# A change to a kernel

A Trainium2 kernel in raw Bass. Each change is traced through the code before it is run; then its result is given, and at the end why.

## The inputs

From the reference program:

~~~python
kernel_name = 'mk_seq_postln_d1_jaxref_r4_b1a3d0'
~~~

The reference program's inputs, by name, type and shape:

~~~text
L0_attn_x: float32 [4, 2048, 256]
L0_attn_norm_w: float32 [256]
L0_attn_in_proj_w: float32 [1024, 256]
L0_attn_out_proj_w: float32 [256, 512]
L0_attn_conv_w_f: float32 [512, 1, 4]
L0_attn_conv_b_f: float32 [512]
L0_attn_xproj_w_f: float32 [48, 512]
L0_attn_dtproj_w_f: float32 [512, 16]
L0_attn_dtproj_b_f: float32 [512]
L0_attn_A_log_f: float32 [512, 16]
L0_attn_D_f: float32 [512]
L0_attn_conv_w_b: float32 [512, 1, 4]
L0_attn_conv_b_b: float32 [512]
L0_attn_xproj_w_b: float32 [48, 512]
L0_attn_dtproj_w_b: float32 [512, 16]
L0_attn_dtproj_b_b: float32 [512]
L0_attn_A_log_b: float32 [512, 16]
L0_attn_D_b: float32 [512]
L0_ffn_gate_w: float32 [10, 256]
L0_ffn_gate_b: float32 [10]
L0_ffn_expert_w: float32 [8, 256, 256]
L0_ffn_expert_b: float32 [8, 256]
~~~

## The kernel

This version passes the check below. Parts that the changes do not touch are left out, as marked.

~~~python
import concourse.bass as bass
from concourse import mybir
from contextlib import ExitStack
B, L, DM = 4, 2048, 256
DI, NS, TAPS, RANK = 512, 16, 4, 16
P = 128
T = 512
NCH = B * L // T
CPB = L // T
CT = DI // P
TT = T // P
KC = DM // P
HALO = TAPS - 1
SEG = T + 2
NE, NR = 8, 10
EPS = 1e-5
HUGE = 3.0e38
SERIES_A, SERIES_B, SERIES_C = 3 ** -0.5, -(3 ** 0.5) / 4, 13 / 16
LOG_MARGIN = 8e-8
ON_DVE = (12, 14)
RING = 4
XDBL = 8
LAG = 3
N_DVE, N_POOL = len(ON_DVE), NS - len(ON_DVE)
def before(n, on_dve):
    return sum((m in ON_DVE) == on_dve for m in range(n))
def wait(eng, sem, value):
    if not isinstance(value, int) or value > 0:
        eng.wait_ge(sem, value)
def hold(eng, sem, value, spare):
    eng.wait_ge(sem, value)
    eng.sem_inc(spare, 1)
def rank_of_backward(i):
    return (i & (NCH - CPB)) + (CPB - 1 - (i & (CPB - 1)))
def mamba_moe(nc, x, in_w, out_w, norm_w, conv_w, conv_b, xproj_w, dt_w, dt_b, a_log, d_skip,
              gate_w, gate_b, expert_w, expert_b, out):
    fp32, bf16 = mybir.dt.float32, mybir.dt.bfloat16
    ALU, ACT, AX = mybir.AluOpType, mybir.ActivationFunctionType, mybir.AxisListType
    y_dram = [nc.dram_tensor(f"y_dir{d}", [NCH, P, CT * T], fp32, kind="Internal").ap() for d in (0, 1)]
    z_dram = nc.dram_tensor("silu_z", [NCH, P, CT * T], fp32, kind="Internal").ap()
    x_chunk = x.rearrange("(c t p) e -> c p t e", t=TT, p=P)
    out_chunk = out.rearrange("(c t p) e -> c p t e", t=TT, p=P)
    ctx = ExitStack()
    with ctx:
        def sem(name):
            return ctx.enter_context(nc.semaphore(name))
        with ExitStack() as one:
            def sb(name, shape, dt=fp32):
                return one.enter_context(nc.sbuf_tensor(name, shape, dt))
            def pb(name, shape):
                return one.enter_context(nc.psum_tensor(name, shape, fp32))
# ... lines 52 to 151 left out
            SMALL = 13
            def last_column(d):
                return T if d == 0 else 1
            def carry_column(d):
                return 0 if d == 0 else SEG - 1
            def run(eng, unit):
                unit(0, 0, True)
                unit(0, 1, False)
                with eng.Fori(1, NCH) as i:
                    unit(i, 0, False)
                    unit(i, 1, False)
            block = one.enter_context(nc.Block())
            @block.sync
            def _(sp):
                sp.dma_start(w_norm[:, :], norm_w).then_inc(s_small, 16)
                sp.dma_start(w_in[:, :, :], in_w.rearrange("(k p) e -> p k e", p=P)).then_inc(s_small, 16)
                sp.dma_start(xb[:, :, :], x_chunk[0, :, :, :]).then_inc(x_loaded, 16)
                for d in (0, 1):
                    sp.dma_start(taps[:, d, :, :], conv_w[d]).then_inc(s_small, 16)
                    sp.dma_start(b_conv[:, d, :], conv_b[d]).then_inc(s_small, 16)
                    sp.dma_start(skip[:, d, :], d_skip[d]).then_inc(s_small, 16)
                    sp.dma_start(b_dt[:, d, :], dt_b[d]).then_inc(s_small, 16)
                    sp.dma_start(neg_a[:, d, :, :], a_log[d]).then_inc(s_small, 16)
                sp.dma_start(w_dt[:, :, :], dt_w.rearrange("d r e -> r d e")).then_inc(s_small, 16)
                sp.wait_ge(s_xpad, 1)
                for d in (0, 1):
                    w = xproj_w[d].rearrange("(t p) e -> p t e", p=P)
                    sp.dma_start(w_x[:, d, :, 0:RANK], w[:, :, 0:RANK]).then_inc(s_xproj, 16)
                    for q in (1, 2, 3):
                        sp.dma_start(w_x[:, d, :, 32 * q:32 * q + 32], w[:, :, RANK:RANK + 2 * NS]).then_inc(s_xproj, 16)
                sp.wait_ge(xT_ready, 2)
                sp.dma_start(xb[:, :, :], x_chunk[rank_of_backward(0), :, :, :]).then_inc(x_loaded, 16)
                def unit(i, d, first):
                    u = 2 * i + d
                    j = (i + 1) % NCH if isinstance(i, int) else (i + 1) & (NCH - 1)
                    hold(sp, xT_ready, 2 * (u + 1) + 2, spare)
                    sp.dma_start(xb[:, :, :], x_chunk[j if d == 0 else rank_of_backward(j), :, :, :]).then_inc(x_loaded, 16)
                    if not first:
                        hold(sp, y_taken, u, spare)
                        c = i if d == 1 else rank_of_backward(i - 1)
                        sp.dma_start(y_dram[1 - d][c, :, :], ys[:, :, :].rearrange("p t n -> p (t n)")).then_inc(y_stored, 16)
                    if d == 1:
                        hold(sp, sz_ready, i + 2, spare)
                        sp.dma_start(z_dram[j, :, :], sz[:, :, :].rearrange("p t n -> p (t n)")).then_inc(sz_stored, 16)
                sp.wait_ge(sz_ready, 1)
                sp.dma_start(z_dram[0, :, :], sz[:, :, :].rearrange("p t n -> p (t n)")).then_inc(sz_stored, 16)
                run(sp, unit)
                sp.wait_ge(y_taken, 2 * NCH)
                sp.dma_start(y_dram[1][rank_of_backward(NCH - 1), :, :], ys[:, :, :].rearrange("p t n -> p (t n)")).then_inc(y_stored, 16)
                sp.wait_ge(y_stored, 16 * 2 * NCH)
                sp.wait_ge(sz_stored, 16 * (NCH + 1))
                sp.wait_ge(x_loaded, 16 * (2 * NCH + 2))
            @block.tensor
            def _(pe):
                w = work
                def project(slot, p, d, j):
# ... lines 208 to 243 left out
                    if slot in (q + 1, q + 2):
                        for m in (2 * (slot - q) - 2, 2 * (slot - q) - 1):
# ... lines 246 to 252 left out
                            last.then_inc(pre_ready, 1)
                    if slot in (q + 3, q + 4, q + 5, q + 6) and d == 0:
                        m = slot - q - 3
                        if m < 2:
# ... lines 257 to 263 left out
                def reduce(u, m):
                    if m in ON_DVE:
                        pe.wait_ge(hc_dve, N_DVE * u + before(m, True) + 1)
                    else:
                        pe.wait_ge(hc_pool, N_POOL * u + before(m, False) + 1)
                    for t in range(CT):
                        last = nc.tensor.matmul(y_ps[:, t, :], ident[:, :], state[:, m % RING, t, 1:T + 1], start=False, stop=(m == NS - 1))
                    last.then_inc(reduced, 1)
                def unit(i, d, first):
                    u = 2 * i + d
                    for n in range(NS):
# ... lines 275 to 283 left out
                        nc.tensor.matmul(c_ps[:, :], row_sel[:, NS + n:NS + n + 1].to_broadcast([P, P]), parts[:, d, :],
                                         start=True, stop=True).then_inc(c_ready, 1)
                        if n < LAG and not first:
                            reduce(u - 1, NS - LAG + n)
                        if n == LAG:
# ... lines 289 to 303 left out
                for m in range(NS - LAG, NS):
                    reduce(2 * NCH - 1, m)
            @block.scalar
            def _(act):
                def normalise(p):
                    act.wait_ge(x_loaded, 16 * (p + 1))
                    wait(act, xn_done, p)
                    for t in range(TT):
                        last = nc.scalar.activation(junk[:, t, :], xb[:, t, :], ACT.Square, accum_out=sq[:, t:t + 1])
                    last.then_inc(sq_done, 1)
                def project(slot, p, d, j):
# ... lines 315 to 351 left out
                    if slot == q + 5:
                        act.wait_ge(series_ready, p + 1)
                        nc.scalar.activation(ebuf[:, :, :], ebuf[:, :, :], ACT.Ln, bias=1.0).then_inc(log_ready, 1)
                    if slot in (q + 4, q + 5, q + 6, q + 7) and d == 0:
                        for m in (slot - q - 4,):
                            act.wait_ge(z_ready, 4 * j + m + 1)
                            if m == 0:
                                wait(act, sz_stored, 16 * j)
                            nc.scalar.activation(sz[:, m, :], work[m % 2][:, :], ACT.Copy).then_inc(z_taken, 1)
                    if slot == q + 7 and d == 0:
                        act.wait_ge(z_taken, 4 * j + 4)
                        nc.scalar.activation(sz[:, :, :], sz[:, :, :], ACT.Silu).then_inc(sz_ready, 1)
                def unit(i, d, first):
                    u = 2 * i + d
                    for n in range(NS):
# ... lines 367 to 371 left out
                        last.then_inc(decay_ready, 1)
                        if not (isinstance(i, int) and i == 0):
                            if n in ON_DVE:
                                act.wait_ge(carry_dve, N_DVE * (u - 2) + before(n, True) + 1)
                            else:
                                act.wait_ge(carry_pool, N_POOL * (u - 2) + before(n, False) + 1)
                        if not (first and n < RING):
                            act.wait_ge(reduced, 16 * u + n - RING + 1)
                        nc.scalar.activation(state[:, n % RING, :, carry_column(d)], carry[:, d, n, :], ACT.Copy).then_inc(carry_in, 1)
                        if n == LAG and not first:
                            act.wait_ge(reduced, 16 * u)
                            wait(act, y_stored, 16 * (u - 1))
                            nc.scalar.activation(ys[:, :, :], y_ps[:, :, :], ACT.Copy).then_inc(y_taken, 1)
                        if n not in ON_DVE:
                            c = N_POOL * u + before(n, False)
                            act.wait_ge(c_ready, 16 * u + n + 1)
                            if not (first and before(n, False) < 2):
                                act.wait_ge(hc_pool, c - 1)
                            nc.scalar.activation(c_sb[:, before(n, False) % 2, :], c_ps[:, :], ACT.Copy).then_inc(c_copied, 1)
# ... lines 391 to 401 left out
                run(act, unit)
                act.wait_ge(reduced, 16 * 2 * NCH)
                act.wait_ge(y_stored, 16 * (2 * NCH - 1))
                nc.scalar.activation(ys[:, :, :], y_ps[:, :, :], ACT.Copy).then_inc(y_taken, 1)
            @block.vector
            def _(dve):
                def normalise(p):
                    dve.wait_ge(rstd_done, p + 1)
                    for t in range(TT):
                        last = nc.vector.tensor_scalar(xb[:, t, :], xb[:, t, :], rstd[:, t:t + 1], None, ALU.mult)
                    last.then_inc(xn_done, 1)
                def project(slot, p, d, j):
                    q = XDBL
                    if slot == 8:
                        dve.wait_ge(conv_ready, 4 * p + 4)
                        src, dst = (T, 0) if d == 0 else (0, T)
                        nc.vector.tensor_scalar(xi[:, d, :, dst:dst + HALO], xi[:, d, :, src:src + HALO],
                                                limits[:, 0, bass.ds(j, 1)], limits[:, 1, bass.ds(j, 1)], ALU.min, ALU.max).then_inc(halo_moved, 1)
                    if slot == q + 1:
                        dve.wait_ge(high_ready, p + 1)
                        nc.vector.tensor_tensor(out=part_f[64:128, :], in0=work[0][64:128, :], in1=parts[64:128, d, :], op=ALU.subtract).then_inc(rest_ready, 1)
                        dve.wait_ge(rest_ready, p + 1)
                        nc.vector.tensor_copy(parts[64:96, d, :], part_f[64:96, :])
                        nc.vector.tensor_copy(part_m[96:128, :], part_f[96:128, :]).then_inc(mid_ready, 1)
                        dve.wait_ge(mid_ready, p + 1)
                        nc.vector.tensor_tensor(out=parts[96:128, d, :], in0=part_f[96:128, :], in1=part_m[96:128, :], op=ALU.subtract).then_inc(split_done, 1)
                    if slot == q + 4:
                        dve.wait_ge(square_ready, p + 1)
                        nc.vector.scalar_tensor_tensor(out=series[:, :, :], in0=series[:, :, :], scalar=SERIES_C, in1=ebuf[:, :, :],
                                                       op0=ALU.add, op1=ALU.mult).then_inc(series_ready, 1)
                    if slot == q + 5:
                        dve.wait_ge(log_ready, p + 1)
                        nc.vector.scalar_tensor_tensor(out=ebuf[:, :, :], in0=ebuf[:, :, :], scalar=LOG_MARGIN, in1=series[:, :, :],
                                                       op0=ALU.add, op1=ALU.min).then_inc(soft_ready, 1)
                def unit(i, d, first):
                    u = 2 * i + d
                    for n in range(NS):
                        if n == 0:
                            dve.wait_ge(dx_ready, u + 1)
                        dve.wait_ge(b_ready, 16 * u + n + 1)
                        if not (first and n < RING):
                            dve.wait_ge(reduced, 16 * u + n - RING + 1)
                        nc.vector.tensor_tensor(out=state[:, n % RING, :, 1:T + 1], in0=dx[:, d, :, :],
                                                in1=b_ps[:, :].unsqueeze(1).to_broadcast([P, CT, T]), op=ALU.mult).then_inc(drive_ready, 1)
                        dve.wait_ge(drive_ready, 16 * u + n + 1)
                        dve.wait_ge(decay_ready, 16 * u + n + 1)
                        dve.wait_ge(carry_in, 16 * u + n + 1)
                        step = slice(None, None, 1 if d == 0 else -1)
                        a = decay[:, n % 2, :, :].rearrange("p t n -> p (t n)")[:, step]
                        b = state[:, n % RING, :, :].rearrange("p t n -> p (t n)")[:, step]
                        nc.vector.tensor_tensor_scan(b, a, b, 0.0, ALU.mult, ALU.add).then_inc(scan_done, 1)
                        if n in ON_DVE:
                            dve.wait_ge(scan_done, 16 * u + n + 1)
# ... lines 455 to 457 left out
                            nc.vector.tensor_scalar(carry[:, d, n, :], state[:, n % RING, :, last_column(d)],
                                                    limit_now[:, d, 0:1], limit_now[:, d, 1:2], ALU.min, ALU.max).then_inc(carry_dve, 1)
                            dve.wait_ge(carry_dve, N_DVE * u + before(n, True) + 1)
                            nc.vector.tensor_tensor(out=state[:, n % RING, :, 1:T + 1], in0=state[:, n % RING, :, 1:T + 1],
                                                    in1=c_ps[:, :].unsqueeze(1).to_broadcast([P, CT, T]), op=ALU.mult).then_inc(hc_dve, 1)
                        if n == 4:
                            dve.wait_ge(carry_pool, N_POOL * u + 1)
# ... lines 465 to 470 left out
                for d in (0, 1):
                    for t in range(CT):
                        for k in range(TAPS):
                            nc.vector.tensor_scalar(tap_diag[:, d, t, k, :], ident[:, :], taps[:, d, t, k:k + 1], None, ALU.mult)
                        last = nc.vector.tensor_scalar(skip_diag[:, d, t, :], ident[:, :], skip[:, d, t:t + 1], None, ALU.mult)
                last.then_inc(s_diags, 1)
                dve.wait_ge(s_aexp, 1)
                nc.vector.tensor_scalar(neg_a[:, :, :, :], neg_a[:, :, :, :], -1.0, None, ALU.mult).then_inc(s_nega, 1)
                dve.wait_ge(s_zeroed, 6)
                nc.vector.tensor_copy(limit_now[:, 0, :], limits[:, :, 0]).then_inc(limit_set, 1)
# ... lines 481 to 486 left out
            def _(pool):
                def normalise(p):
                    hold(pool, sq_done, p + 1, spare)
                    nc.gpsimd.tensor_scalar(rstd[:, :], sq[:, :], 1.0 / DM, EPS, ALU.mult, ALU.add).then_inc(rstd_mid, 1)
                    pool.wait_ge(rstd_mid, p + 1)
                    nc.gpsimd.tensor_tensor(out=rstd[:, :], in0=rstd[:, :], in1=half_power[:, :], op=ALU.pow).then_inc(rstd_done, 1)
                def project(slot, p, d, j):
                    q = XDBL
                    if slot == q + 5:
                        pool.wait_ge(soft_ready, p + 1)
                        nc.gpsimd.tensor_tensor(out=delta[:, d, :, :], in0=delta[:, d, :, :], in1=ebuf[:, :, :], op=ALU.add).then_inc(delta_ready, 1)
                    if slot == q + 6:
                        pool.wait_ge(delta_ready, p + 1)
                        nc.gpsimd.tensor_tensor(out=dx[:, d, :, :], in0=delta[:, d, :, :], in1=xc[:, :, :], op=ALU.mult).then_inc(dx_ready, 1)
                def unit(i, d, first):
                    u = 2 * i + d
                    pool.wait_ge(limit_set, u + 1)
                    for n in range(NS):
                        if n not in ON_DVE:
                            c = N_POOL * u + before(n, False)
                            hold(pool, scan_done, 16 * u + n + 1, spare)
                            nc.gpsimd.tensor_scalar(carry[:, d, n, :], state[:, n % RING, :, last_column(d)],
                                                    limit_now[:, d, 0:1], limit_now[:, d, 1:2], ALU.min, ALU.max).then_inc(carry_pool, 1)
                            pool.wait_ge(c_copied, c + 1)
                            pool.wait_ge(carry_pool, c + 1)
                            nc.gpsimd.tensor_tensor(out=state[:, n % RING, :, 1:T + 1], in0=state[:, n % RING, :, 1:T + 1],
                                                    in1=c_sb[:, before(n, False) % 2, :].unsqueeze(1).to_broadcast([P, CT, T]), op=ALU.mult).then_inc(hc_pool, 1)
                        if n == 13:
                            normalise(u + 2)
                        project(n, u + 1, 1 - d, i + d)
                nc.gpsimd.memset(w_x[:, :, :, :], 0.0).then_inc(s_xpad, 1)
                nc.gpsimd.memset(ident[:, :], 0.0).then_inc(s_ident, 1)
                nc.gpsimd.memset(row_sel[:, :], 0.0).then_inc(s_sel, 1)
                nc.gpsimd.memset(decay[:, :, :, :], 0.0).then_inc(s_zeroed, 1)
                nc.gpsimd.memset(state[:, :, :, :], 0.0).then_inc(s_zeroed, 1)
                nc.gpsimd.memset(xi[:, :, :, :], 0.0).then_inc(s_zeroed, 1)
                nc.gpsimd.memset(carry[:, :, :, :], 0.0).then_inc(s_zeroed, 1)
                nc.gpsimd.memset(half_power[:, :], -0.5)
                nc.gpsimd.memset(series_b[:, :], SERIES_B)
                nc.gpsimd.memset(limits[:, 0, :], HUGE)
                nc.gpsimd.memset(limits[:, 1, :], -HUGE).then_inc(s_zeroed, 1)
                pool.wait_ge(s_zeroed, 5)
                nc.gpsimd.memset(limits[:, :, CPB - 1:NCH:CPB], 0.0).then_inc(s_zeroed, 1)
                pool.wait_ge(s_ident, 1)
                nc.gpsimd.affine_select(out=ident[:, :], in_=ident[:, :], compare_op=ALU.not_equal, fill=1.0,
                                        base=0, pattern=[[-1, P]], channel_multiplier=1).then_inc(s_ident, 1)
                for q in (1, 2, 3):
                    pool.wait_ge(s_sel, q)
                    nc.gpsimd.affine_select(out=row_sel[:, :], in_=row_sel[:, :], compare_op=ALU.not_equal, fill=1.0,
                                            base=-32 * q, pattern=[[-1, 32]], channel_multiplier=1).then_inc(s_sel, 1)
                normalise(0)
                for slot in range(NS):
                    project(slot, 0, 0, 0)
                normalise(1)
                run(pool, unit)
        experts(nc, sem, x_chunk, out_chunk, y_dram, z_dram, out_w, gate_w, gate_b, expert_w, expert_b)
def experts(nc, sem, x_chunk, out_chunk, y_dram, z_dram, out_w, gate_w, gate_b, expert_w, expert_b):
    fp32 = mybir.dt.float32
    ALU, ACT, AX = mybir.AluOpType, mybir.ActivationFunctionType, mybir.AxisListType
    EP = NE // 2
    ITEMS = TT * EP + TT // 2
    ADDS = TT * NE + TT // 2
    BIAS_ITEM = 2 * EP
    BANKS = 3
    assert ITEMS % BANKS == 0
    LINKS = 23
    def adds_until(m):
        half, rest = divmod(m, ITEMS // 2)
        return half * (ADDS // 2) + (ADDS // 2 if rest == BIAS_ITEM else 2 * (rest + 1))
    with ExitStack() as two:
        def sb(name, shape, dt=fp32):
            return two.enter_context(nc.sbuf_tensor(name, shape, dt))
        def pb(name, shape):
            return two.enter_context(nc.psum_tensor(name, shape, fp32))
        ident = sb("ident2", [P, P])
        w_out = sb("w_out", [P, CT, DM])
        w_gate = sb("w_gate", [P, KC, NR])
        b_gate = sb("b_gate", [P, NR])
        w_exp = sb("w_exp", [P, KC, NE * DM])
        b_exp = sb("b_exp", [NE, DM])
        first_key = sb("first_key", [P, TT, NR])
        half_power = sb("half_power2", [P, TT])
        yf = sb("yf", [P, 2, CT, T])
        yb = sb("yb", [P, 2, CT, T])
        sz = sb("sz2", [P, 2, CT, T])
        xr = sb("xr", [P, 2, TT, DM])
        v = sb("v", [P, 2, TT, DM])
        x1T = sb("x1T", [P, 2, KC, T])
        stats = sb("stats", [P, 2, TT, 6])
        mv = sb("mv", [P, 2, TT, 2])
        rs = sb("rs", [P, 2, TT])
        lg = sb("lg", [P, TT, NR])
        pr = sb("pr", [P, TT, NR])
        left = sb("left", [P, TT, NR])
        key = sb("key", [P, TT, NR])
        hot1 = sb("hot1", [P, TT, NR])
        hot2 = sb("hot2", [P, TT, NR])
        red = sb("red", [P, 8, TT])
        cw = sb("cw", [P, 2, TT, NR])
        cwT = sb("cwT", [NE, T])
        pO = [pb(f"pO{k}", [P, T]) for k in (0, 1)]
        pT = [pb(f"pT{k}", [P, T]) for k in (0, 1)]
# ... lines 589 to 601 left out
        rs_ready = [sem(f"rs_ready{k}") for k in (0, 1)]
        norm_ready = [sem(f"norm_ready{k}") for k in (0, 1)]
        x1T_ready = sem("x1T_ready")
        x1T_taken = sem("x1T_taken")
        gate_ready = sem("gate_ready")
        lg_ready = sem("lg_ready")
        pr_ready = sem("pr_ready")
        router_step = sem("router_step")
        cwT_ready = sem("cwT_ready")
        cwT_taken = sem("cwT_taken")
        item_ready = sem("item_ready")
        added = sem("added")
        stored = sem("stored")
        def run(eng, body):
            body(0, 0)
            with eng.Fori(0, (NCH - 4) // 2) as g:
                body(2 * g + 1, 1)
                body(2 * g + 2, 0)
            for c in (NCH - 3, NCH - 2, NCH - 1):
                body(c, c % 2)
        def exists(c, ahead):
            return not isinstance(c, int) or c + ahead < NCH
        def loads_of(c, slot):
            return 64 * ((c - slot) // 2 + 1) if isinstance(c, int) else 32 * (c - slot) + 64
        block = two.enter_context(nc.Block())
        @block.sync
        def _(sp):
            def load(c, slot):
                for dst, src in ((yf, y_dram[0]), (yb, y_dram[1]), (sz, z_dram)):
                    sp.dma_start(dst[:, slot, :, :].rearrange("p t n -> p (t n)"), src[c, :, :]).then_inc(in_loaded[slot], 16)
                sp.dma_start(xr[:, slot, :, :], x_chunk[c, :, :, :]).then_inc(in_loaded[slot], 16)
            load(0, 0)
            sp.dma_start(w_out[:, :, :], out_w.rearrange("(k p) e -> p k e", p=P)).then_inc(w_loaded, 16)
            sp.dma_start(w_gate[:, :, :], gate_w.rearrange("(k p) e -> p k e", p=P)).then_inc(w_loaded, 16)
            sp.dma_start(b_gate[:, :], gate_b.partition_broadcast(P)).then_inc(w_loaded, 16)
            sp.dma_start(b_exp[:, :], expert_b).then_inc(w_loaded, 16)
            load(1, 1)
            for e in range(NE):
                sp.dma_start(w_exp[:, :, e * DM:(e + 1) * DM], expert_w[e].rearrange("(k p) e -> p k e", p=P)).then_inc(w_loaded, 16)
            sp.wait_ge(v_ready, 2)
            load(2, 0)
            def body(c, slot):
                if exists(c, 3):
                    hold(sp, v_ready, 2 * (c + 2), spare2)
                    load(c + 3, 1 - slot)
                hold(sp, norm_ready[1], c + 1, spare2)
                sp.dma_start(out_chunk[c, :, :, :], v[:, slot, :, :]).then_inc(stored, 16)
            run(sp, body)
            sp.wait_ge(stored, 16 * NCH)
        @block.gpsimd
        def _(pool):
            def gate(c, slot):
                pool.wait_ge(in_loaded[slot], loads_of(c, slot))
                nc.gpsimd.tensor_tensor(out=yf[:, slot, :, :], in0=yf[:, slot, :, :], in1=yb[:, slot, :, :], op=ALU.add).then_inc(summed, 1)
                pool.wait_ge(summed, c + 1)
                nc.gpsimd.tensor_tensor(out=yf[:, slot, :, :], in0=yf[:, slot, :, :], in1=sz[:, slot, :, :], op=ALU.mult).then_inc(gated, 1)
            def root(k, c, eps):
                hold(pool, mv_ready[k], c + 1, spare2)
                nc.gpsimd.tensor_scalar(rs[:, k, :], mv[:, k, :, 1], eps, None, ALU.add).then_inc(rs_mid[k], 1)
                pool.wait_ge(rs_mid[k], c + 1)
                nc.gpsimd.tensor_tensor(out=rs[:, k, :], in0=rs[:, k, :], in1=half_power[:, :], op=ALU.pow).then_inc(rs_ready[k], 1)
            def body(c, slot):
                if exists(c, 1):
                    root(0, c + 1, 4 * EPS)
                if exists(c, 2):
                    gate(c + 2, slot)
                root(1, c, EPS)
            nc.gpsimd.memset(ident[:, :], 0.0).then_inc(made, 1)
            nc.gpsimd.memset(half_power[:, :], -0.5)
            for e in range(NR):
                nc.gpsimd.memset(first_key[:, :, e], 16.0 - e)
            pool.wait_ge(made, 1)
            nc.gpsimd.affine_select(out=ident[:, :], in_=ident[:, :], compare_op=ALU.not_equal, fill=1.0,
                                    base=0, pattern=[[-1, P]], channel_multiplier=1).then_inc(made, 1)
            gate(0, 0)
            root(0, 0, 4 * EPS)
            gate(1, 1)
            run(pool, body)
        @block.tensor
        def _(pe):
            def project(c, slot):
                pe.wait_ge(gated, c + 1)
                wait(pe, v_ready, 2 * c)
                for t in range(TT):
                    for k in range(CT):
                        last = nc.tensor.matmul(pO[t // 2][:, (t % 2) * DM:(t % 2 + 1) * DM], yf[:, slot, k, t * P:(t + 1) * P], w_out[:, k, :],
                                                start=(k == 0), stop=(k == CT - 1))
                    if t % 2:
                        last.then_inc(proj_ready, 1)
            def transpose(c, slot):
                pe.wait_ge(norm_ready[0], c + 1)
                wait(pe, cwT_taken, c)
                for k in range(KC):
                    for t in range(TT):
                        last = nc.tensor.transpose(pT[k][:, t * P:(t + 1) * P], v[:, slot, t, k * P:(k + 1) * P], ident[:, :])
                    last.then_inc(x1T_ready, 1)
            def router(c, slot):
                pe.wait_ge(x1T_taken, 2 * c + 2)
                for t in range(TT):
                    for k in range(KC):
                        last = nc.tensor.matmul(pG[:, t * NR:(t + 1) * NR], x1T[:, slot, k, t * P:(t + 1) * P], w_gate[:, k, :],
                                                start=(k == 0), stop=(k == KC - 1))
                last.then_inc(gate_ready, 1)
            def free(c, m):
                if m >= BANKS:
                    pe.wait_ge(added, ADDS * c + adds_until(m - BANKS))
                elif not (isinstance(c, int) and c == 0):
                    pe.wait_ge(added, ADDS * (c - 1) + adds_until(m - BANKS + ITEMS))
            def pairs(c, slot, t):
                for e in range(EP):
                    m = (t // 2) * (ITEMS // 2) + (t % 2) * EP + e
                    free(c, m)
                    for k in range(KC):
                        last = nc.tensor.matmul(pE[m % BANKS][:, :], x1T[:, slot, k, t * P:(t + 1) * P], w_exp[:, k, e * 2 * DM:(e + 1) * 2 * DM],
                                                start=(k == 0), stop=(k == KC - 1))
                    last.then_inc(item_ready, 1)
            def biases(c, half):
                m = half * (ITEMS // 2) + BIAS_ITEM
                pe.wait_ge(cwT_taken, c + 1)
                free(c, m)
                for t in (0, 1):
                    at = (2 * half + t) * P
                    last = nc.tensor.matmul(pE[m % BANKS][:, t * DM:(t + 1) * DM], cwT[:, at:at + P], b_exp[:, :], start=True, stop=True)
                last.then_inc(item_ready, 1)
            def body(c, slot):
                more = exists(c, 1)
                if more:
                    project(c + 1, 1 - slot)
                pairs(c, slot, 0)
                pe.wait_ge(router_step, LINKS * (c + 1))
                for t in range(TT):
                    last = nc.tensor.transpose(pT[0][0:NE, t * P:(t + 1) * P], cw[:, slot, t, 0:NE], ident[:, :])
                last.then_inc(cwT_ready, 1)
                pairs(c, slot, 1)
                biases(c, 0)
                if more:
                    transpose(c + 1, 1 - slot)
                pairs(c, slot, 2)
                if more:
                    router(c + 1, 1 - slot)
                pairs(c, slot, 3)
                biases(c, 1)
            pe.wait_ge(w_loaded, 16 * (4 + NE))
            pe.wait_ge(made, 2)
            project(0, 0)
            transpose(0, 0)
            router(0, 0)
            run(pe, body)
        @block.scalar
        def _(act):
            def head(c, slot):
                for k in range(KC):
                    act.wait_ge(x1T_ready, 2 * c + k + 1)
                    nc.scalar.activation(x1T[:, slot, k, :], pT[k][:, :], ACT.Copy).then_inc(x1T_taken, 1)
                act.wait_ge(lg_ready, c + 1)
                nc.scalar.activation(pr[:, :, :], lg[:, :, :], ACT.Exp).then_inc(pr_ready, 1)
            def body(c, slot):
                act.wait_ge(cwT_ready, c + 1)
                wait(act, item_ready, ITEMS * c)
                nc.scalar.activation(cwT[:, :], pT[0][0:NE, :], ACT.Copy).then_inc(cwT_taken, 1)
                if exists(c, 1):
                    head(c + 1, 1 - slot)
            head(0, 0)
            run(act, body)
        @block.vector
        def _(dve):
            def residual(c, slot):
                for k in (0, 1):
                    dve.wait_ge(proj_ready, 2 * c + k + 1)
                    if k == 0 and not (isinstance(c, int) and c < 2):
                        dve.wait_ge(stored, 16 * (c - 1))
                    nc.vector.scalar_tensor_tensor(out=v[:, slot, 2 * k:2 * k + 2, :], in0=xr[:, slot, 2 * k:2 * k + 2, :], scalar=4.0,
                                                   in1=pO[k][:, :].rearrange("p (t e) -> p t e", e=DM), op0=ALU.mult, op1=ALU.add).then_inc(v_ready, 1)
                dve.wait_ge(v_ready, 2 * c + 2)
            def moments(k, c, slot):
                for t in range(TT):
                    last = nc.vector.bn_stats(stats[:, k, t, :], v[:, slot, t, :])
                last.then_inc(stat_ready[k], 1)
                hold(dve, stat_ready[k], c + 1, spare2)
                for t in range(TT):
                    last = nc.vector.bn_aggr(mv[:, k, t, :], stats[:, k, t, :])
                last.then_inc(mv_ready[k], 1)
            def norm(k, c, slot):
                dve.wait_ge(rs_ready[k], c + 1)
                for t in range(TT):
                    last = nc.vector.tensor_scalar(v[:, slot, t, :], v[:, slot, t, :], mv[:, k, t, 0:1], rs[:, k, t:t + 1], ALU.subtract, ALU.mult)
                last.then_inc(norm_ready[k], 1)
            def over(col):
                return red[:, col, :].unsqueeze(2).to_broadcast([P, TT, NR])
            def logits(c):
                dve.wait_ge(gate_ready, c + 1)
                nc.vector.tensor_tensor(out=lg[:, :, :], in0=pG[:, 0:TT * NR].rearrange("p (t e) -> p t e", e=NR),
                                        in1=b_gate[:, :].unsqueeze(1).to_broadcast([P, TT, NR]), op=ALU.add).then_inc(router_step, 1)
                dve.wait_ge(router_step, LINKS * c + 1)
                nc.vector.tensor_reduce(red[:, 0, :], lg[:, :, :], AX.X, ALU.max).then_inc(router_step, 1)
                dve.wait_ge(router_step, LINKS * c + 2)
                nc.vector.tensor_tensor(out=lg[:, :, :], in0=lg[:, :, :], in1=over(0), op=ALU.subtract).then_inc(lg_ready, 1)
            def weights(c, slot):
                n = [2]
                def step(ins):
                    n[0] += 1
                    ins.then_inc(router_step, 1)
                    dve.wait_ge(router_step, LINKS * c + n[0])
                dve.wait_ge(pr_ready, c + 1)
                step(nc.vector.tensor_reduce(red[:, 1, :], pr[:, :, :], AX.X, ALU.add))
                step(nc.vector.reciprocal(red[:, 1, :], red[:, 1, :]))
                step(nc.vector.tensor_tensor(out=pr[:, :, :], in0=pr[:, :, :], in1=over(1), op=ALU.mult))
                for r, (src, hot) in enumerate(((pr, hot1), (left, hot2))):
                    step(nc.vector.tensor_reduce(red[:, 2, :], src[:, :, :], AX.X, ALU.max))
                    step(nc.vector.tensor_tensor(out=key[:, :, :], in0=src[:, :, :], in1=over(2), op=ALU.is_equal))
                    step(nc.vector.tensor_tensor(out=key[:, :, :], in0=key[:, :, :], in1=first_key[:, :, :], op=ALU.mult))
                    step(nc.vector.tensor_reduce(red[:, 3, :], key[:, :, :], AX.X, ALU.max))
                    step(nc.vector.tensor_tensor(out=hot[:, :, :], in0=key[:, :, :], in1=over(3), op=ALU.is_equal))
                    if r == 0:
                        step(nc.vector.scalar_tensor_tensor(out=left[:, :, :], in0=hot1[:, :, :], scalar=-2.0, in1=pr[:, :, :], op0=ALU.mult, op1=ALU.add))
                step(nc.vector.tensor_tensor(out=hot1[:, :, :], in0=hot1[:, :, :], in1=hot2[:, :, :], op=ALU.add))
                step(nc.vector.tensor_tensor(out=cw[:, slot, :, :], in0=pr[:, :, :], in1=hot1[:, :, :], op=ALU.mult))
                step(nc.vector.tensor_reduce(red[:, 4, :], cw[:, slot, :, 0:NE], AX.X, ALU.add))
                step(nc.vector.tensor_scalar(red[:, 5, :], red[:, 4, :], 0.0, None, ALU.is_le))
                step(nc.vector.tensor_tensor(out=red[:, 4, :], in0=red[:, 4, :], in1=red[:, 5, :], op=ALU.add))
                step(nc.vector.reciprocal(red[:, 4, :], red[:, 4, :]))
                step(nc.vector.tensor_tensor(out=cw[:, slot, :, :], in0=cw[:, slot, :, :], in1=over(4), op=ALU.mult))
                assert n[0] == LINKS
            def add_pairs(c, slot, t):
                for e in range(NE):
                    m = (t // 2) * (ITEMS // 2) + (t % 2) * EP + e // 2
                    done = adds_until(m) - 2 + e % 2
                    dve.wait_ge(item_ready, ITEMS * c + m + 1)
                    if e:
                        dve.wait_ge(added, ADDS * c + done)
                    nc.vector.scalar_tensor_tensor(out=v[:, slot, t, :], in0=pE[m % BANKS][:, (e % 2) * DM:(e % 2 + 1) * DM],
                                                   scalar=cw[:, slot, t, e:e + 1], in1=v[:, slot, t, :], op0=ALU.mult, op1=ALU.add).then_inc(added, 1)
            def add_biases(c, slot, half):
                m = half * (ITEMS // 2) + BIAS_ITEM
                dve.wait_ge(item_ready, ITEMS * c + m + 1)
                dve.wait_ge(added, ADDS * c + adds_until(m) - 1)
                both = v[:, slot, 2 * half:2 * half + 2, :]
                nc.vector.tensor_tensor(out=both, in0=both, in1=pE[m % BANKS][:, :].rearrange("p (t e) -> p t e", e=DM), op=ALU.add).then_inc(added, 1)
            def body(c, slot):
                more = exists(c, 1)
                if more:
                    residual(c + 1, 1 - slot)
                    moments(0, c + 1, 1 - slot)
                add_pairs(c, slot, 0)
                if more:
                    norm(0, c + 1, 1 - slot)
                add_pairs(c, slot, 1)
                add_biases(c, slot, 0)
                add_pairs(c, slot, 2)
                if more:
                    logits(c + 1)
                add_pairs(c, slot, 3)
                add_biases(c, slot, 1)
                dve.wait_ge(added, ADDS * (c + 1))
                moments(1, c, slot)
                if more:
                    weights(c + 1, 1 - slot)
                norm(1, c, slot)
            dve.wait_ge(made, 2)
            dve.wait_ge(w_loaded, 16 * (4 + NE))
            residual(0, 0)
            moments(0, 0, 0)
            norm(0, 0, 0)
            logits(0)
            weights(0, 0)
            run(dve, body)
def kernel(**inputs):
    import numpy as np
    import concourse.bacc as bacc
    from concourse.bass_utils import run_bass_kernel_spmd as launch
    def channels(w):
        return np.ascontiguousarray(np.swapaxes(w.reshape((-1, P) + w.shape[1:]), 0, 1))
    a = {k.replace("L0_attn_", "").replace("L0_ffn_", ""): np.asarray(v) for k, v in inputs.items()}
    both = lambda name, f: np.stack([f(a[name + "_f"]), f(a[name + "_b"])])
    arrays = {
        "x": np.ascontiguousarray(a["x"].reshape(B * L, DM)),
        "in_w": np.ascontiguousarray(a["in_proj_w"].T),
        "out_w": np.ascontiguousarray(a["out_proj_w"].T),
        "norm_w": channels(a["norm_w"]),
        "conv_w": both("conv_w", lambda w: channels(w[:, 0, :])),
        "conv_b": both("conv_b", channels),
        "xproj_w": both("xproj_w", lambda w: np.ascontiguousarray(w.T)),
        "dt_w": both("dtproj_w", lambda w: np.ascontiguousarray(w.T)),
        "dt_b": both("dtproj_b", channels),
        "a_log": both("A_log", channels),
        "d_skip": both("D", channels),
        "gate_w": np.ascontiguousarray(a["gate_w"].T),
        "gate_b": a["gate_b"],
        "expert_w": a["expert_w"],
        "expert_b": a["expert_b"],
    }
    nc = bacc.Bacc("TRN2", target_bir_lowering=False, num_devices=1)
    aps = {k: nc.dram_tensor(f"in_{k}", v.shape, mybir.dt.from_np(v.dtype), kind="ExternalInput").ap() for k, v in arrays.items()}
    out = nc.dram_tensor("out", (B * L, DM), mybir.dt.float32, kind="ExternalOutput").ap()
    mamba_moe(nc, out=out, **aps)
    r = launch(nc, [{f"in_{k}": v for k, v in arrays.items()}], core_ids=[0])
    return r.results[0]["out"].reshape(B, L, DM)
~~~

## The check

Each version is built for the chip and then run in the instruction-level simulator with its race detector on. The run must end, and the outputs must be finite and agree with the reference within bounds. A version can fail by a data race, a semaphore race, a deadlock, NaN or inf, wrong values, a read of memory that it has not written, or a refusal by the build. The simulator fills memory that was never written with NaN and refuses most reads of bytes that still belong to an earlier tile. The race detector takes semaphore waits and drains, with what follows from them, as order. Queue order serves between TensorE's matmuls and transposes, except in the row-tile case below; on another engine it does not order a compute instruction's write after an earlier compute instruction's read, whatever the distance. It also counts as data races, when nothing orders them, two engines on one PSUM bank and 32-partition quadrant, reads included; two matmuls from different row tiles of one tiling mode into one bank and quadrant; and two Pool instructions in which different Q7 cores both read or both write the same 16 partitions, the cores being counted from each operand's start partition. A wait on an engine's compute instruction covers its earlier compute instructions. Most reads of SBUF or PSUM bytes last written under another tensor's name are refused, padding included.

## Change 1, to the kernel above

~~~diff
--- before.py
+++ after.py
@@ -571,6 +571,7 @@
         sz = sb("sz2", [P, 2, CT, T])
         xr = sb("xr", [P, 2, TT, DM])
         v = sb("v", [P, 2, TT, DM])
+        result = sb("result", [P, 2, TT, DM])
         x1T = sb("x1T", [P, 2, KC, T])
         stats = sb("stats", [P, 2, TT, 6])
         mv = sb("mv", [P, 2, TT, 2])
@@ -645,7 +646,7 @@
                     hold(sp, v_ready, 2 * (c + 2), spare2)
                     load(c + 3, 1 - slot)
                 hold(sp, norm_ready[1], c + 1, spare2)
-                sp.dma_start(out_chunk[c, :, :, :], v[:, slot, :, :]).then_inc(stored, 16)
+                sp.dma_start(out_chunk[c, :, :, :], result[:, slot, :, :]).then_inc(stored, 16)
             run(sp, body)
             sp.wait_ge(stored, 16 * NCH)
         @block.gpsimd
@@ -707,8 +708,8 @@
                     pe.wait_ge(added, ADDS * c + adds_until(m - BANKS))
                 elif not (isinstance(c, int) and c == 0):
                     pe.wait_ge(added, ADDS * (c - 1) + adds_until(m - BANKS + ITEMS))
-            def pairs(c, slot, t):
-                for e in range(EP):
+            def pairs(c, slot, t, which=range(EP)):
+                for e in which:
                     m = (t // 2) * (ITEMS // 2) + (t % 2) * EP + e
                     free(c, m)
                     for k in range(KC):
@@ -733,12 +734,13 @@
                     last = nc.tensor.transpose(pT[0][0:NE, t * P:(t + 1) * P], cw[:, slot, t, 0:NE], ident[:, :])
                 last.then_inc(cwT_ready, 1)
                 pairs(c, slot, 1)
-                biases(c, 0)
                 if more:
                     transpose(c + 1, 1 - slot)
-                pairs(c, slot, 2)
+                biases(c, 0)
+                pairs(c, slot, 2, range(0, 1))
                 if more:
                     router(c + 1, 1 - slot)
+                pairs(c, slot, 2, range(1, EP))
                 pairs(c, slot, 3)
                 biases(c, 1)
             pe.wait_ge(w_loaded, 16 * (4 + NE))
@@ -769,7 +771,7 @@
                 for k in (0, 1):
                     dve.wait_ge(proj_ready, 2 * c + k + 1)
                     if k == 0 and not (isinstance(c, int) and c < 2):
-                        dve.wait_ge(stored, 16 * (c - 1))
+                        dve.wait_ge(norm_ready[1], c - 1)
                     nc.vector.scalar_tensor_tensor(out=v[:, slot, 2 * k:2 * k + 2, :], in0=xr[:, slot, 2 * k:2 * k + 2, :], scalar=4.0,
                                                    in1=pO[k][:, :].rearrange("p (t e) -> p t e", e=DM), op0=ALU.mult, op1=ALU.add).then_inc(v_ready, 1)
                 dve.wait_ge(v_ready, 2 * c + 2)
@@ -781,10 +783,12 @@
                 for t in range(TT):
                     last = nc.vector.bn_aggr(mv[:, k, t, :], stats[:, k, t, :])
                 last.then_inc(mv_ready[k], 1)
-            def norm(k, c, slot):
+            def norm(k, c, slot, dst):
                 dve.wait_ge(rs_ready[k], c + 1)
+                if k == 1 and not (isinstance(c, int) and c < 2):
+                    dve.wait_ge(stored, 16 * (c - 1))
                 for t in range(TT):
-                    last = nc.vector.tensor_scalar(v[:, slot, t, :], v[:, slot, t, :], mv[:, k, t, 0:1], rs[:, k, t:t + 1], ALU.subtract, ALU.mult)
+                    last = nc.vector.tensor_scalar(dst[:, slot, t, :], v[:, slot, t, :], mv[:, k, t, 0:1], rs[:, k, t:t + 1], ALU.subtract, ALU.mult)
                 last.then_inc(norm_ready[k], 1)
             def over(col):
                 return red[:, col, :].unsqueeze(2).to_broadcast([P, TT, NR])
@@ -796,38 +800,55 @@
                 nc.vector.tensor_reduce(red[:, 0, :], lg[:, :, :], AX.X, ALU.max).then_inc(router_step, 1)
                 dve.wait_ge(router_step, LINKS * c + 2)
                 nc.vector.tensor_tensor(out=lg[:, :, :], in0=lg[:, :, :], in1=over(0), op=ALU.subtract).then_inc(lg_ready, 1)
-            def weights(c, slot):
-                n = [2]
-                def step(ins):
-                    n[0] += 1
-                    ins.then_inc(router_step, 1)
-                    dve.wait_ge(router_step, LINKS * c + n[0])
-                dve.wait_ge(pr_ready, c + 1)
-                step(nc.vector.tensor_reduce(red[:, 1, :], pr[:, :, :], AX.X, ALU.add))
-                step(nc.vector.reciprocal(red[:, 1, :], red[:, 1, :]))
-                step(nc.vector.tensor_tensor(out=pr[:, :, :], in0=pr[:, :, :], in1=over(1), op=ALU.mult))
-                for r, (src, hot) in enumerate(((pr, hot1), (left, hot2))):
-                    step(nc.vector.tensor_reduce(red[:, 2, :], src[:, :, :], AX.X, ALU.max))
-                    step(nc.vector.tensor_tensor(out=key[:, :, :], in0=src[:, :, :], in1=over(2), op=ALU.is_equal))
-                    step(nc.vector.tensor_tensor(out=key[:, :, :], in0=key[:, :, :], in1=first_key[:, :, :], op=ALU.mult))
-                    step(nc.vector.tensor_reduce(red[:, 3, :], key[:, :, :], AX.X, ALU.max))
-                    step(nc.vector.tensor_tensor(out=hot[:, :, :], in0=key[:, :, :], in1=over(3), op=ALU.is_equal))
-                    if r == 0:
-                        step(nc.vector.scalar_tensor_tensor(out=left[:, :, :], in0=hot1[:, :, :], scalar=-2.0, in1=pr[:, :, :], op0=ALU.mult, op1=ALU.add))
-                step(nc.vector.tensor_tensor(out=hot1[:, :, :], in0=hot1[:, :, :], in1=hot2[:, :, :], op=ALU.add))
-                step(nc.vector.tensor_tensor(out=cw[:, slot, :, :], in0=pr[:, :, :], in1=hot1[:, :, :], op=ALU.mult))
-                step(nc.vector.tensor_reduce(red[:, 4, :], cw[:, slot, :, 0:NE], AX.X, ALU.add))
-                step(nc.vector.tensor_scalar(red[:, 5, :], red[:, 4, :], 0.0, None, ALU.is_le))
-                step(nc.vector.tensor_tensor(out=red[:, 4, :], in0=red[:, 4, :], in1=red[:, 5, :], op=ALU.add))
-                step(nc.vector.reciprocal(red[:, 4, :], red[:, 4, :]))
-                step(nc.vector.tensor_tensor(out=cw[:, slot, :, :], in0=cw[:, slot, :, :], in1=over(4), op=ALU.mult))
-                assert n[0] == LINKS
-            def add_pairs(c, slot, t):
-                for e in range(NE):
+            def weights(c, slot, stage):
+                taken = (2, 5, 10, 16, LINKS)[stage]
+                def after(steps):
+                    dve.wait_ge(router_step, LINKS * c + steps)
+                def largest(src, hot, steps):
+                    after(steps)
+                    nc.vector.tensor_reduce(red[:, 2, :], src[:, :, :], AX.X, ALU.max).then_inc(router_step, 1)
+                    after(steps + 1)
+                    nc.vector.tensor_tensor(out=key[:, :, :], in0=src[:, :, :], in1=over(2), op=ALU.is_equal).then_inc(router_step, 1)
+                    after(steps + 2)
+                    nc.vector.tensor_tensor(out=key[:, :, :], in0=key[:, :, :], in1=first_key[:, :, :], op=ALU.mult).then_inc(router_step, 1)
+                    after(steps + 3)
+                    nc.vector.tensor_reduce(red[:, 3, :], key[:, :, :], AX.X, ALU.max).then_inc(router_step, 1)
+                    after(steps + 4)
+                    nc.vector.tensor_tensor(out=hot[:, :, :], in0=key[:, :, :], in1=over(3), op=ALU.is_equal).then_inc(router_step, 1)
+                if stage == 0:
+                    dve.wait_ge(pr_ready, c + 1)
+                    nc.vector.tensor_reduce(red[:, 1, :], pr[:, :, :], AX.X, ALU.add).then_inc(router_step, 1)
+                    after(taken + 1)
+                    nc.vector.reciprocal(red[:, 1, :], red[:, 1, :]).then_inc(router_step, 1)
+                    after(taken + 2)
+                    nc.vector.tensor_tensor(out=pr[:, :, :], in0=pr[:, :, :], in1=over(1), op=ALU.mult).then_inc(router_step, 1)
+                if stage == 1:
+                    largest(pr, hot1, taken)
+                if stage == 2:
+                    after(taken)
+                    nc.vector.scalar_tensor_tensor(out=left[:, :, :], in0=hot1[:, :, :], scalar=-2.0, in1=pr[:, :, :], op0=ALU.mult, op1=ALU.add).then_inc(router_step, 1)
+                    largest(left, hot2, taken + 1)
+                if stage == 3:
+                    after(taken)
+                    nc.vector.tensor_tensor(out=hot1[:, :, :], in0=hot1[:, :, :], in1=hot2[:, :, :], op=ALU.add).then_inc(router_step, 1)
+                    after(taken + 1)
+                    nc.vector.tensor_tensor(out=cw[:, slot, :, :], in0=pr[:, :, :], in1=hot1[:, :, :], op=ALU.mult).then_inc(router_step, 1)
+                    after(taken + 2)
+                    nc.vector.tensor_reduce(red[:, 4, :], cw[:, slot, :, 0:NE], AX.X, ALU.add).then_inc(router_step, 1)
+                    after(taken + 3)
+                    nc.vector.tensor_scalar(red[:, 5, :], red[:, 4, :], 0.0, None, ALU.is_le).then_inc(router_step, 1)
+                    after(taken + 4)
+                    nc.vector.tensor_tensor(out=red[:, 4, :], in0=red[:, 4, :], in1=red[:, 5, :], op=ALU.add).then_inc(router_step, 1)
+                    after(taken + 5)
+                    nc.vector.reciprocal(red[:, 4, :], red[:, 4, :]).then_inc(router_step, 1)
+                    after(taken + 6)
+                    nc.vector.tensor_tensor(out=cw[:, slot, :, :], in0=cw[:, slot, :, :], in1=over(4), op=ALU.mult).then_inc(router_step, 1)
+            def add_pairs(c, slot, t, which=range(EP)):
+                for e in range(2 * which[0], 2 * which[-1] + 2):
                     m = (t // 2) * (ITEMS // 2) + (t % 2) * EP + e // 2
                     done = adds_until(m) - 2 + e % 2
                     dve.wait_ge(item_ready, ITEMS * c + m + 1)
-                    if e:
+                    if done:
                         dve.wait_ge(added, ADDS * c + done)
                     nc.vector.scalar_tensor_tensor(out=v[:, slot, t, :], in0=pE[m % BANKS][:, (e % 2) * DM:(e % 2 + 1) * DM],
                                                    scalar=cw[:, slot, t, e:e + 1], in1=v[:, slot, t, :], op0=ALU.mult, op1=ALU.add).then_inc(added, 1)
@@ -844,26 +865,29 @@
                     moments(0, c + 1, 1 - slot)
                 add_pairs(c, slot, 0)
                 if more:
-                    norm(0, c + 1, 1 - slot)
+                    norm(0, c + 1, 1 - slot, v)
                 add_pairs(c, slot, 1)
                 add_biases(c, slot, 0)
-                add_pairs(c, slot, 2)
+                add_pairs(c, slot, 2, range(0, 3))
                 if more:
                     logits(c + 1)
-                add_pairs(c, slot, 3)
+                add_pairs(c, slot, 2, range(3, EP))
+                for e in range(EP):
+                    if more:
+                        weights(c + 1, 1 - slot, e)
+                    add_pairs(c, slot, 3, range(e, e + 1))
                 add_biases(c, slot, 1)
                 dve.wait_ge(added, ADDS * (c + 1))
                 moments(1, c, slot)
-                if more:
-                    weights(c + 1, 1 - slot)
-                norm(1, c, slot)
+                norm(1, c, slot, result)
             dve.wait_ge(made, 2)
             dve.wait_ge(w_loaded, 16 * (4 + NE))
             residual(0, 0)
             moments(0, 0, 0)
-            norm(0, 0, 0)
+            norm(0, 0, 0, v)
             logits(0)
-            weights(0, 0)
+            for stage in range(4):
+                weights(0, 0, stage)
             run(dve, body)
 def kernel(**inputs):
     import numpy as np
~~~

### Trace

1. The diff, in order.
- New SBUF tensor `result` [P, 2, TT, DM] fp32, 8 KiB per partition.
- SP stores `result[:, slot]` instead of `v[:, slot]`, still on `stored`.
- PE `pairs` takes a subset `which`.
- PE body: `transpose(c + 1)` precedes `biases(c, 0)`; `router(c + 1)` follows item 9 only.
- `residual` waits on `norm_ready[1]` ≥ c-1 instead of `stored`.
- `norm` takes `dst`; with k == 1 it waits on `stored` ≥ 16(c-1).
- `weights` is cut into stages 0 to 3; the wait after its last step goes.
- `add_pairs` takes `which`, and its wait tests `done` instead of `e`.
- DVE body: `logits` goes between items 11 and 12, and one stage before each of items 13 to 16. Prologue calls are adapted.

2. Space and first writes. The large phase-two tensors are `w_exp` 16 KiB, `yf`/`yb`/`sz` 48 KiB, `xr`, `v`, `x1T` and `result` 8 KiB each, `w_out` 4 KiB: about 100 KiB, far below the usable limit. `result` is written by `norm(1, c, slot, result)` in all four t before SP passes `hold(sp, norm_ready[1], c + 1, spare2)`. The operands of that tensor_scalar are SBUF fp32, legal.

3. Constants. ITEMS = 18, ADDS = 34. `adds_until` gives 2, 4, ..., 16 for m = 0..7, 17 for m = 8, 19 for m = 9, 25 for m = 12, 33 for m = 16, 34 for m = 17. In `add_pairs`, m = 9 now gives `done` = 17, the bias add; m = 12 gives 23 and 24. At m = 0, e = 0 there is no wait. Is v then settled? For c ≥ 1, `dve.wait_ge(added, ADDS * (c + 1))` in the previous body covers norm(0, c). For c = 0, the `router_step` waits of logits and weights cover norm(0, 0). Closed.

4. Can the new PE order deadlock? `transpose(c + 1)` waits `norm_ready[0]` ≥ c+2, which DVE issues after the adds of items 0 to 3 only. It also waits `cwT_taken` ≥ c+1; ACT gives that after `cwT_ready` c+1, already issued by PE. `biases(c, 0)` then needs free(8): `added` ≥ 12. Item 9 needs 14. `router(c + 1)` needs `x1T_taken` 2c+4, from ACT head(c+1), which needs only the transposes. Items 10, 11 and 12 need 16, 17 and 19 adds. DVE can produce 17 from items up to 8 and 19 from item 9. Its logits needs `gate_ready`, before item 10 on PE. Stage 0 needs `pr_ready`, produced from `lg_ready`. No cycle appears.

5. PSUM reuse. ACT reads pT[0][0:NE] before `cwT_taken`, and the transposes wait for it. pT[1]'s last ACT read is covered by `pe.wait_ge(x1T_taken, 2 * c + 2)` in the earlier router. pG's last reader, logits(c), precedes adds of chunk c that PE has waited on. The declaration of pG is left out; no new access depends on its place. pE is guarded by `free` with unchanged m order: 7, 8, 9, 10. Closed.

6. `weights` counts. logits makes steps 1 and 2; stage 0 makes three (to 5), stage 1 five (to 10), stage 2 six (to 16), stage 3 seven (to 23 = LINKS). Each dependent instruction has `after` with its predecessor's count: `largest(left, hot2, taken + 1)` starts at 11, right after `left`. The overwritten columns of `red` and `key` are reached only after a wait on their last reader.

7. The dropped last wait: is the final cw write visible to `add_pairs(c + 1, ..., 0)`? The adds of item 16 and bias 17 come after stage 3, and `dve.wait_ge(added, ADDS * (c + 1))` covers them and all earlier DVE instructions. In the prologue, `dve.wait_ge(v_ready, 2 * c + 2)` in residual(1, 1) covers it. PE still waits `router_step` ≥ LINKS * (c + 1). The cw slot being overwritten was read by chunk c-1's adds and transposes, covered by `added` and `item_ready` waits. Closed.

8. v reuse. residual(c) overwrites the slot that norm(1, c-2) read. That norm's increment takes `norm_ready[1]` to c-1, the awaited value. SP no longer reads v. For c = 2 the value is 1; for c = 15 it is 14. Closed.

9. result reuse. norm(1, c) overwrites the slot of chunk c-2 and waits `stored` ≥ 16(c-1), the total of stores 0 to c-2. Can store c-1 already contribute? In the old code, residual(c) waited for that total before norm(1, c-1), and SP could issue store c-1 only after norm(1, c-1). So only stores up to c-2 existed at the wait.

10. Now with c = 2. body(0, 0) runs norm(1, 0) with no stored wait; `norm_ready[1]` = 1 and SP issues store 0. In the loop with g = 0, body(1, 1): residual(2, 0) waits only `norm_ready[1]` ≥ 1. norm(1, 1) takes the branch since c is an expression, and waits `stored` ≥ 0, met at once. `norm_ready[1]` = 2 lets SP issue store 1. SP's lines between the stores are `hold` on v_ready, `load`, and `hold` on norm_ready[1]; none waits on `stored`. So stores 0 and 1 may be in flight together.

11. Then norm(1, 2) waits `stored` ≥ 16. Store 0 adds 16 and store 1 adds 16, so by the count alone either one, or a mixture, meets it. Does one SP queue order them? The Trainium skill's DMA page says completion is not FIFO per issuing engine, and that two in-flight DMAs sharing one semaphore can satisfy a wait before the earlier has fully landed. `v_ready` no longer follows a stored wait in `residual`.

12. By the count alone, the middle trip repeats it. At c = 8 the wait is 112, for stores 0 to 6. norm(1, 7) needed only 96, stores 0 to 5. At c = 15 the wait is 224, with stores 13 and 14 outstanding. The final `sp.wait_ge(stored, 16 * NCH)` takes all 256 and is unambiguous. The other semaphores do not share this: `in_loaded` is per slot, and its next load into a slot follows residual's v_ready.

13. Consequence: DVE may also overwrite a `result` slot while its earlier store still reads it. That data race stems from the ambiguous wait, which is met first and is itself a semaphore fault. Arithmetic and the rest of the order hold. The forecast is a semaphore race on `stored` at the wait of norm(1, 2). The uncertainty is whether the detector takes DMAs of one queue as completing in order.

Verdict before the run: it fails with a semaphore race (chance of passing: 14 in 100).

### Result

The version failed with a semaphore race.

~~~text
SemaphoreRace: DVE (I-6233) waits for semaphore $187 stored >= 208, which can be met by SP (I-3971) (incremented it to 208) and also by SP (I-3976) (incremented it to 224): on hardware the wait may pass after either.
~~~

## Trying a fix

Steps 10 to 12 found this: the DVE wait for 208 is norm(1, 14), meant for stores up to 12, but store 13, whose SP increment reaches 224, may already be in flight. The fix separates the two `result` slots in the count, so each gets its own semaphore.

~~~diff
--- before.py
+++ after.py
@@ -613,5 +613,5 @@
         item_ready = sem("item_ready")
         added = sem("added")
-        stored = sem("stored")
+        stored = [sem(f"stored{k}") for k in (0, 1)]
         def run(eng, body):
             body(0, 0)
@@ -647,7 +647,8 @@
                     load(c + 3, 1 - slot)
                 hold(sp, norm_ready[1], c + 1, spare2)
-                sp.dma_start(out_chunk[c, :, :, :], result[:, slot, :, :]).then_inc(stored, 16)
+                sp.dma_start(out_chunk[c, :, :, :], result[:, slot, :, :]).then_inc(stored[slot], 16)
             run(sp, body)
-            sp.wait_ge(stored, 16 * NCH)
+            for k in (0, 1):
+                sp.wait_ge(stored[k], 8 * NCH)
         @block.gpsimd
         def _(pool):
@@ -787,5 +788,5 @@
                 dve.wait_ge(rs_ready[k], c + 1)
                 if k == 1 and not (isinstance(c, int) and c < 2):
-                    dve.wait_ge(stored, 16 * (c - 1))
+                    dve.wait_ge(stored[slot], 8 * (c - slot))
                 for t in range(TT):
                     last = nc.vector.tensor_scalar(dst[:, slot, t, :], v[:, slot, t, :], mv[:, k, t, 0:1], rs[:, k, t:t + 1], ALU.subtract, ALU.mult)
~~~

norm(1, c) now waits for 8 * (c - slot) on its own slot: 16 at c = 2, 112 at c = 14, the total of that slot's stores up to c-2. Store c follows norm(1, c), so no later increment can meet the wait. SP collects 128 from each at the end. New risks are one more semaphore against the limit and a second fault in the reordered router steps; a recount of those finds none. Chance of passing: 91 in 100.

The patched version passed the check.

The pass confirms the cause: with one count per `result` slot, the wait of norm(1, c) can be met only by that slot's earlier stores, so the patch cures the fault (it was not run on a chip). It adds no order between neighbouring stores, which may still overlap, and it keeps the whole change; it gives up only one more semaphore. The other counted DMA waits printed in this phase show no further place to mend: `in_loaded` is already per slot.

## Why change 1 failed

The case turns on a rule about waits for at least a count: an increment that the wait did not count is safe when it is ordered after the wait, or after the increments that the wait counted. The Trainium skill's DMA page asks for one semaphore per in-flight slot.

In the original kernel `residual(c)` held the wait ahead of norm(1, c-1), so SP could not yet issue store c-1.

On a chip, not run: DVE could overwrite a `result` slot while its earlier store still reads it.

The trace in hindsight. Steps 10 to 12 decided it. Step 13 forecast the right kind of fault but placed it at the wait of norm(1, 2); the reported wait is that of norm(1, 14). Why the earlier waits were not the ones reported is not shown. The result settles the doubt of step 13 for this wait: the checker did not take these two stores of one queue as completing in order. The data race on `result[:, 0]` was not reported; the patched version excludes it with the per-slot wait. Step 5 noted that pG's declaration is left out, but the finding does not rest on it.

To carry over. When a wait on a shared DMA semaphore moves later, check whether a DMA that it does not count can now be issued before the wait is met. If it can, and it is not ordered after the completion of the DMAs that the wait counts, restore one of these orders or count per buffer slot, as `stored[slot]` does here.
